# Layer norm, causal attention and block-quantised gated feed-forward, summed in parallel

A Trainium2 kernel in Tile, and a series of changes to it. Each change is traced through the code, then its result is given.

The kernel normalises 128-token tiles, projects them to queries, keys and values kept in DRAM, and runs a block-quantised gated network on the same normalised tokens. For each pair of heads, `maxima` computes row maxima and sums, and `weigh` then forms exponentials in `pr` tiles and multiplies them with the values into the PSUM tile `y`; `finish` projects the result and adds the network's part. Six PSUM banks are handed out by `Banks`, and `y` and `acc` take the other two. Generators for these jobs are interleaved by `merge`, which uses a modelled clock (`passed`, `Later`) to choose the order in which instructions are issued. Under `tc.manual_schedule` the listed engines keep that order, and tile slots with the framework's semaphores order the engines against each other.

## The inputs

The reference program's inputs, by name, type and shape:

~~~text
L0_attn_x: float32 [8, 1024, 512]
L0_attn_W_attn: float32 [512, 1536]
L0_attn_b_attn: float32 [1536]
L0_attn_W_proj: float32 [512, 512]
L0_attn_b_proj: float32 [512]
L0_ffn_w_gate: float32 [1408, 512]
L0_ffn_w_up: float32 [1408, 512]
L0_ffn_w_down: float32 [512, 1408]
~~~

## The kernel

This version passes the check below.

~~~python
import itertools
from contextlib import ExitStack
import concourse.bass as bass
import concourse.tile as tile
from concourse import mybir
from concourse.masks import make_causal_mask, make_identity
from concourse._compat import with_exitstack
F32 = mybir.dt.float32
F32R = mybir.dt.float32r
BF16 = mybir.dt.bfloat16
I32 = mybir.dt.int32
AF = mybir.ActivationFunctionType
ALU = mybir.AluOpType
AX = mybir.AxisListType
PSUM = bass.MemoryType.PSUM
DRAM = bass.MemoryType.DRAM
P = 128
HEADS = 16
BLOCK = 16
EPS = 1e-5
MASKED = -1e30
@with_exitstack
def kernel_body(
    ctx: ExitStack,
    tc: tile.TileContext,
    x: bass.AP,
    w_attn: bass.AP,
    b_attn: bass.AP,
    w_proj: bass.AP,
    b_proj: bass.AP,
    w_gate: bass.AP,
    w_up: bass.AP,
    w_down: bass.AP,
    out: bass.AP,
):
    nc = tc.nc
    B, S, D = x.shape
    I = w_gate.shape[0]
    HD = D // HEADS
    NC = D // P
    NI = I // P
    NT = S // P
    QT = 2
    QW = QT * P
    HPC = P // HD
    HU = 2
    NU = HEADS // HU
    assert NU == NT
    QG = 4
    W = QG * P
    AHEAD = 2 * NT
    LAG = 2
    LAST = NT + 2
    SOONER = 0.3
    QUEUE = 2.0
    LATE = 0.6
    SURE = 0.4
    SPREAD = 1.4
    HOP = 0.2
    TABLE = 1.3
    AHEAD_OF_OTHERS = 0.6
    SCALE = HD**-0.5
    CW = 4 * P
    chunks = [(c, min(CW, I - c)) for c in range(0, I, CW)]
    const = ctx.enter_context(tc.tile_pool(name="const", bufs=1))
    p1 = ctx.enter_context(tc.tile_pool(name="p1", bufs=1))
    p2 = ctx.enter_context(tc.tile_pool(name="p2", bufs=2))
    p3 = ctx.enter_context(tc.tile_pool(name="p3", bufs=3))
    p4 = ctx.enter_context(tc.tile_pool(name="p4", bufs=4))
    p5 = ctx.enter_context(tc.tile_pool(name="p5", bufs=5))
    p6 = ctx.enter_context(tc.tile_pool(name="p6", bufs=6))
    p8 = ctx.enter_context(tc.tile_pool(name="p8", bufs=8))
    dram = ctx.enter_context(tc.tile_pool(name="dram", bufs=6, space=DRAM))
    ps_g = ctx.enter_context(tc.tile_pool(name="ps_g", bufs=1, space=PSUM))
    ps_a = ctx.enter_context(tc.tile_pool(name="ps_a", bufs=1, space=PSUM))
    ident = const.tile([P, P], F32, name="ident")
    make_identity(nc, ident)
    mask = const.tile([P, P], F32, name="mask")
    make_causal_mask(nc, mask, mask_val=MASKED)
    power = const.tile([P, 1], F32, name="power")
    nc.gpsimd.memset(power, -0.5)
    pick_f = p2.tile([P, HPC, P], F32, name="full")
    pick = const.tile([P, HPC, P], F32R, name="pick")
    nc.gpsimd.memset(pick_f, 0.0)
    for k in range(HPC):
        nc.gpsimd.memset(pick_f[k * HD : (k + 1) * HD, k, :], 1.0)
    nc.vector.tensor_copy(pick, pick_f)
    zeros = p2.tile([P, W], F32, name="high")
    nc.gpsimd.memset(zeros, 0.0)
    shifts = []
    for k in range(2):
        sh = const.tile([P, W], F32R, name=f"shT{k}")
        nc.vector.tensor_copy(sh, zeros)
        shifts.append(sh)
    bqk = const.tile([P, 2, NC], F32, name="bqk")
    bv = const.tile([P, NC], F32, name="bv")
    bp = const.tile([P, D], F32, name="bp")
    wgT = const.tile([P, NC, I], F32, name="wgT")
    wuT = const.tile([P, NC, I], F32, name="wuT")
    wdT = const.tile([P, NI, D], F32, name="wdT")
    wa_in = w_attn.rearrange("(c p) f -> p c f", p=P)
    wp_in = w_proj.rearrange("(c p) f -> p c f", p=P)
    clock = [0.0]
    free = {"act": 0.0, "dve": 0.0, "pool": 0.0}
    table = [None]
    waiting_list = []
    def on(engine, us, after=0.0):
        free[engine] = max(free[engine], clock[0], after + HOP) + us
        return free[engine]
    def act(columns, after=0.0, function="other"):
        if function == "other":
            function = table[0]
        switch = TABLE if function != table[0] else 0.0
        table[0] = function
        return on("act", 0.17 + 0.00083 * columns + switch, after)
    def dve(us, after=0.0):
        return on("dve", us, after)
    def pool(us, after=0.0):
        return on("pool", us, after)
    class Later:
        def __init__(self, us, action):
            self.due, self.action = clock[0] + us, action
            waiting_list.append(self)
        def now(self):
            if self.action is not None:
                action, self.action = self.action, None
                action()
    def passed(us):
        end = clock[0] + us
        while True:
            due = [e for e in waiting_list if e.due <= end]
            if not due:
                break
            first = min(due, key=lambda e: e.due)
            waiting_list.remove(first)
            clock[0] = max(clock[0], first.due)
            first.now()
        clock[0] = end
    class Banks:
        def __init__(self):
            self.tiles = [ps_g.tile([P, W], F32, name=f"bank{k}") for k in range(6)]
            self.at = [0.0] * 6
            self.held = set()
        def when(self, count):
            return sorted(self.at)[count - 1] if count else 0.0
        def take(self):
            while len(self.held) == len(self.tiles):
                passed(0.2)
            k = min((k for k in range(len(self.tiles)) if k not in self.held), key=self.at.__getitem__)
            self.at[k] = float("inf")
            self.held.add(k)
            return k, self.tiles[k]
        def expect(self, k, time):
            self.at[k] = time
        def back(self, k, time):
            self.at[k] = time
            self.held.remove(k)
    banks = Banks()
    class Ring:
        def __init__(self, pool, name, src, count=None):
            self.pool, self.name, self.src, self.count = pool, name, src, count
            self.cols = itertools.cycle(range(0, src.shape[2], 2 * P))
            self.loaded, self.later = [], []
        def load_in(self, us):
            self.later.append(Later(us, self.load))
        def load(self):
            if self.count is not None:
                self.count -= 1
                if self.count < 0:
                    return
            col = next(self.cols)
            w = self.pool.tile([P, NC, 2 * P], F32, name=self.name)
            nc.sync.dma_start(out=w, in_=self.src[:, :, col : col + 2 * P])
            self.loaded.append(w)
        def take(self):
            while not self.loaded:
                self.later.pop(0).now()
            return self.loaded.pop(0)
    ring_a = Ring(p2, "wa", wa_in, (B * NT - AHEAD) // QT * 3 * D // (2 * P))
    ring_p = Ring(p1, "wp", wp_in)
    def load_biases():
        nc.sync.dma_start(out=bv, in_=b_attn[2 * D : 3 * D].rearrange("(c p) -> p c", p=P))
        nc.sync.dma_start(out=bp, in_=b_proj.partition_broadcast(P))
        wide = p1.tile([P, NC, P], F32, name="inv_y")
        nc.vector.tensor_copy(wide, bv.unsqueeze(2).broadcast_to([P, NC, P]))
        for half in range(2):
            wp = ring_p.take()
            k, bank = banks.take()
            pb = bank[:, : 2 * P]
            for c in range(NC):
                nc.tensor.matmul(pb, lhsT=wide[:, c, :], rhs=wp[:, c, :], start=(c == 0), stop=(c == NC - 1))
            cols = slice(half * 2 * P, (half + 1) * 2 * P)
            nc.vector.tensor_tensor(bp[:, cols], pb, bp[:, cols], ALU.add)
            ring_p.load()
            passed(1.8)
            banks.back(k, dve(0.4))
    running = []
    class Quantised:
        def __init__(self, src, w, xs, after=0.0):
            while len(running) > 1:
                running[0].done()
            running.append(self)
            self.out, self.end = xs, 0.0
            self.left = []
            start = max(0.0, after - clock[0])
            for wide, us, engine, action in self.operations(src, w, xs):
                us = us + wide * w / CW
                self.left.append(Later(start, lambda us=us, engine=engine, action=action: self.one(us, engine, action)))
                start += SPREAD * us
            self.expected = clock[0] + start
        def one(self, us, engine, action):
            action()
            self.end = on(engine, us, self.end)
        def ready(self):
            return self.expected if any(e.action for e in self.left) else self.end
        def wait(self):
            while self.ready() > clock[0] + 0.05:
                yield 0.0, self.ready(), 1
        def done(self):
            for entry in self.left:
                entry.now()
            if self in running:
                running.remove(self)
            return self.out
        def operations(self, src, w, xs):
            nb = w // BLOCK
            blocks = lambda a: a.rearrange("p (n e) -> p n e", e=BLOCK)
            spread = lambda a: a.unsqueeze(2).broadcast_to([P, nb, BLOCK])
            scale = p4.tile([P, CW // BLOCK], F32, name="scale")[:, :nb]
            inv = p4.tile([P, CW // BLOCK], F32, name="inv")[:, :nb]
            step = p2.tile([P, CW], F32, name="step")[:, :w]
            def scales():
                nc.vector.tensor_scalar(scale, scale, 1.0 / 6.0, 1e-12, ALU.mult, ALU.max)
                nc.vector.reciprocal(inv, scale)
                nc.vector.tensor_scalar_mul(inv, inv, 1.0 - 2.0**-24)
            def powers():
                nc.vector.tensor_scalar(
                    step.bitcast(I32), xs.bitcast(I32), 0x7F800000, None, ALU.bitwise_and
                )
                nc.vector.tensor_scalar(step, step, 1.0, 1.5 * 2.0**22, ALU.max, ALU.mult)
            return [
                (
                    0.68,
                    0.0,
                    "dve",
                    lambda: nc.vector.tensor_reduce(
                        scale, blocks(src), AX.X, ALU.max, apply_absolute_value=True
                    ),
                ),
                (0.2, 0.5, "dve", scales),
                (0.7, 0.0, "dve", lambda: nc.vector.tensor_tensor(blocks(xs), blocks(src), spread(inv), ALU.mult)),
                (0.87, 0.0, "dve", powers),
                (0.7, 0.0, "dve", lambda: nc.vector.tensor_tensor(xs, xs, step, ALU.add)),
                (0.7, 0.0, "dve", lambda: nc.vector.tensor_tensor(xs, xs, step, ALU.subtract)),
                (0.7, 0.0, "dve", lambda: nc.vector.tensor_tensor(blocks(xs), blocks(xs), spread(scale), ALU.mult)),
            ]
    def transposed(dst, src, n):
        k, bank = banks.take()
        for i in range(n):
            nc.tensor.transpose(bank[:, i * P : (i + 1) * P], src[:, i * P : (i + 1) * P], ident)
        nc.scalar.copy(dst, bank[:, : n * P].rearrange("p (n e) -> p n e", e=P))
        end = act(n * P, clock[0] + 0.11 * n)
        banks.back(k, end)
        return end
    def weights_quantised():
        pieces = []
        for src, dst in ((w_gate, wgT), (w_up, wuT), (w_down, wdT)):
            rows, cols = src.shape
            for r in range(0, rows, P):
                for c in range(0, cols, CW):
                    pieces.append((src, dst, r, c, min(CW, cols - c)))
        def load(src, dst, r, c, w):
            raw = p3.tile([P, CW], F32, name="hid")[:, :w]
            nc.sync.dma_start(out=raw, in_=src[r : r + P, c : c + w])
            return raw
        loaded = [load(*piece) for piece in pieces[:3]]
        done = []
        yield 0.0, clock[0] + 4.0, 0
        for k, piece in enumerate(pieces):
            raw = loaded.pop(0)
            done.append((piece, Quantised(raw, piece[4], raw)))
            while len(done) > (1 if k + 1 < len(pieces) else 0):
                (_, dst, r, c, w), wq = done.pop(0)
                yield from wq.wait()
                transposed(dst[:, c // P : (c + w) // P, r : r + P], wq.done(), w // P)
                if len(pieces) > k + 2:
                    loaded.append(load(*pieces[k + 2]))
                yield 0.11 * w / P, 0.0, 0, 0.5
    def load_tokens(tl):
        tl.xt = p2.tile([P, D], F32, name="xt")
        nc.sync.dma_start(out=tl.xt, in_=x[tl.b, tl.t * P : (tl.t + 1) * P, :])
    def normed(tl):
        xt = tl.xt
        stats = p4.tile([P, 6], F32, name="stats")
        mv = p4.tile([P, 2], F32, name="mv")
        rstd = p4.tile([P, 1], F32, name="rstd")
        nc.vector.bn_stats(stats, xt)
        nc.vector.bn_aggr(mv, stats)
        nc.vector.tensor_scalar_add(rstd, mv[:, 1:2], EPS)
        nc.gpsimd.tensor_tensor(rstd, rstd, power, ALU.pow)
        end = pool(0.6, dve(1.1))
        def apply():
            nc.vector.tensor_scalar(xt, xt, mv[:, 0:1], rstd, ALU.subtract, ALU.mult)
            tl.ready = dve(0.57)
            tl.xn = dram.tile([P, D], F32, name="xn_kept", bufs=AHEAD + LAG + 4)
            tl.kept = Later(tl.ready - clock[0] + 0.5, lambda: nc.sync.dma_start(out=tl.xn, in_=xt))
        tl.applied = Later(end - clock[0] + HOP, apply)
    def prepare(n):
        pair = tiles[n : n + QT]
        if pair[0].t == 0:
            batches.append(Batch())
        batch = batches[pair[0].b]
        xnT = p1.tile([P, NC, QW], F32, name="xnT")
        for i, tl in enumerate(pair):
            while tl.applied is None:
                yield 0.0, clock[0] + 0.5, 0
            tl.applied.now()
            yield 0.0, tl.ready, 1
            end = transposed(xnT[:, :, i * P : (i + 1) * P], tl.xt, NC)
            yield 0.45, 0.0, 0
            tl.kept.now()
        for i, tl in enumerate(tiles[n + QT : n + 2 * QT]):
            Later(0.5 + i, lambda tl=tl: load_tokens(tl))
            Later(6.0 + 2 * i, lambda tl=tl: normed(tl))
        yield from project(batch, xnT, pair[0].t // QT, end, n < AHEAD)
    stored = []
    def settle(entries):
        while entries:
            entries.pop(0).now()
    def quantised(tl):
        tl.kept.now()
        xs = p1.tile([P, CW], F32, name="xs")
        nc.sync.dma_start(out=xs, in_=tl.xn)
        yield 0.0, clock[0] + 5.0, 0
        xq = Quantised(xs, D, xs)
        yield from xq.wait()
        xqT = p3.tile([P, NC, P], F32, name="xqT")
        tl.there = transposed(xqT, xq.done(), NC)
        tl.xqT = xqT
        yield 0.45, 0.0, 0
    resident_a = []
    def project(batch, xnT, g, after, first):
        yield 0.0, after, 1
        for s in range(2):
            for f in range(0, NC, 2):
                if first:
                    halves = [w[:, :, :] for w in resident_a[s * NC + f : s * NC + f + 2]]
                else:
                    wa = ring_a.take()
                    halves = [wa[:, :, j * P : (j + 1) * P] for j in range(2)]
                k, bank = banks.take()
                pq = bank.rearrange("p (j t) -> p j t", j=2)
                for j in range(2):
                    for c in range(NC):
                        nc.tensor.matmul(
                            pq[:, j, :],
                            lhsT=halves[j][:, c, :],
                            rhs=xnT[:, c, :],
                            start=(c == 0),
                            stop=(c == NC - 1),
                        )
                if not first:
                    ring_a.load_in(3.44 + HOP)
                settle(stored)
                full = p2.tile([P, 2, QW], F32, name="full")
                for j in range(2):
                    nc.scalar.activation(
                        full[:, j, :],
                        pq[:, j, :],
                        AF.Identity,
                        bias=bqk[:, s, f + j : f + j + 1],
                        scale=SCALE if s == 0 else 1.0,
                    )
                    end = act(QW, clock[0] + 1.7 * (j + 1))
                banks.back(k, end)
                high = p2.tile([P, 2, QW], F32R, name="high")
                low = full.bitcast(F32R)
                def split(full=full, high=high, low=low):
                    nc.vector.tensor_copy(high, full)
                    nc.vector.tensor_tensor(low, full, high.bitcast(F32), ALU.subtract)
                    dve(1.15)
                def store(s=s, f=f, high=high, low=low):
                    for piece, part in ((0, high), (1, low)):
                        nc.sync.dma_start(
                            out=batch.qk[s, piece, f : f + 2, :, g * QW : (g + 1) * QW].rearrange("f p t -> p f t"),
                            in_=part.bitcast(F32),
                        )
                stored.append(Later(end - clock[0] - 0.3, split))
                stored.append(Later(end - clock[0] + 2.0, store))
                yield 3.44, 0.0, 1
        for f in range(0, NC, 2):
            wa = resident_a[2 * NC + f // 2] if first else ring_a.take()
            k, bank = banks.take()
            pv = bank.rearrange("p (i t) -> p i t", i=QT)
            for i in range(QT):
                for c in range(NC):
                    nc.tensor.matmul(
                        pv[:, i, :],
                        lhsT=xnT[:, c, i * P : (i + 1) * P],
                        rhs=wa[:, c, :],
                        start=(c == 0),
                        stop=(c == NC - 1),
                    )
            if not first:
                ring_a.load_in(3.44 + HOP)
            settle(stored)
            v_out = p2.tile([P, QT, 2 * P], F32, name="full")
            nc.scalar.copy(v_out, pv)
            end = act(W, clock[0] + 3.44)
            banks.back(k, end)
            def store(f=f, v_out=v_out):
                nc.sync.dma_start(
                    out=batch.v[g * QT : (g + 1) * QT, :, f * P : (f + 2) * P].rearrange("t p e -> p t e"), in_=v_out
                )
            stored.append(Later(end - clock[0] + 0.5, store))
            yield 3.44, 0.0, 1
    def load_half(un, h):
        f, r0 = un.u * HU // HPC, un.u * HU % HPC
        for name, pool, s, pieces, lst in (("qs", p5, 0, (0, 0, 1, 1), un.qs), ("ks", p6, 1, (0, 1, 0, 1), un.ks)):
            tl = pool.tile([P, HU, W], F32R, name=name)
            for g, piece in enumerate(pieces):
                nc.sync.dma_start(
                    out=tl.bitcast(F32)[g * HD : (g + 1) * HD],
                    in_=un.batch.qk[s, piece, f, r0 * HD : (r0 + HU) * HD, h * W : (h + 1) * W].rearrange(
                        "(r d) t -> d r t", d=HD
                    ),
                )
            lst.append(tl)
    def load_values(un):
        for h in range(2):
            v = p4.tile([P, QG, HU * HD], F32, name="vs")
            cols = slice(un.u * HU * HD, (un.u + 1) * HU * HD)
            nc.sync.dma_start(
                out=v, in_=un.batch.v[h * QG : (h + 1) * QG, :, cols].rearrange("t p e -> p t e")
            )
            un.vs.append(v)
    def maxima(un):
        NK = QG * HU
        neg = p2.tile([P, 3, NK], F32, name="neg")
        sums = p2.tile([P, 3, NK], F32, name="row_sums")
        older = []
        def summed(bank, sc, n, kind, k, count):
            for j in range(count):
                part = sc[:, j * n : (j + 1) * n]
                nc.scalar.activation(
                    part,
                    part,
                    AF.Exp,
                    bias=neg[:, kind, k + j : k + j + 1],
                    accum_out=sums[:, kind, k + j : k + j + 1],
                )
                end = act(n, 0.0, "exp") + 0.27
                free["act"] = end
            banks.back(bank, end)
        blocks = []
        for t in range(NT):
            for h in range(t // QG):
                blocks += [(t, h, (r,)) for r in range(HU)]
            if t % QG < 2:
                blocks.append((t, t // QG, range(HU)))
            else:
                blocks += [(t, t // QG, (r,)) for r in range(HU)]
        for t, h, heads in blocks:
            Q, i = t // QG, t % QG
            while len(un.qs) <= Q:
                yield 0.0, clock[0] + 0.5, 0
            n = W if h < Q else (i + 1) * P
            kind, k, count = Q + h, i * HU + heads[0], len(heads)
            bank, sc = banks.take()
            for j, r in enumerate(heads):
                nc.tensor.matmul(
                    sc[:, j * n : (j + 1) * n],
                    lhsT=un.qs[Q][:, r, i * P : (i + 1) * P],
                    rhs=un.ks[h][:, r, :n],
                    start=True,
                    stop=True,
                )
            cost = count * max(0.11, n * 0.000444)
            end = clock[0] + cost
            each = sc[:, : count * n].rearrange("p (r c) -> p r c", r=count)
            if h == Q:
                corner = each[:, :, n - P : n]
                nc.vector.tensor_tensor(corner, corner, mask.unsqueeze(1).broadcast_to([P, count, P]), ALU.add)
                end = dve(0.16 + 0.135 * count, end)
            nc.vector.tensor_reduce(neg[:, kind, k : k + count], each, AX.X, ALU.max, negate=True)
            end = dve(0.16 + 0.00103 * n * count, end)
            block = (bank, sc, n, kind, k, count)
            older.append(Later(end - clock[0] + LATE, lambda block=block: summed(*block)))
            banks.expect(bank, end + LATE + 0.6 + 0.4 * count)
            while len(older) > 3:
                older.pop(0).now()
            yield cost, free["dve"] - QUEUE, 1
        yield 0.0, end + LATE + 1.0, 0
        settle(older)
        least = p2.tile([P, NK], F32, name="least")
        nc.vector.tensor_tensor(least, neg[:, 1, :], neg[:, 2, :], ALU.min)
        gap = p2.tile([P, 2, NK], F32, name="gap")
        for part in range(2):
            nc.vector.tensor_tensor(gap[:, part, :], least, neg[:, 1 + part, :], ALU.subtract)
        yield 0.0, dve(0.6), 0
        nc.scalar.activation(gap, gap, AF.Exp)
        yield 0.0, act(2 * NK, 0.0, "exp"), 0
        nc.vector.tensor_tensor(sums[:, 1:, :], sums[:, 1:, :], gap, ALU.mult)
        nc.vector.tensor_tensor(sums[:, 1, :], sums[:, 1, :], sums[:, 2, :], ALU.add)
        high = p2.tile([P, 2, NK], F32R, name="neg_high")
        stat = p2.tile([P, 3, 2, HU, QG], F32, name="stat")
        by_head = lambda a: a.rearrange("p (i r) -> p r i", r=HU)
        for q, source in enumerate((neg[:, 0, :], least)):
            nc.vector.tensor_copy(high[:, q, :], source)
            nc.vector.tensor_copy(stat[:, 0, q], by_head(high.bitcast(F32)[:, q, :]))
            nc.vector.tensor_tensor(stat[:, 1, q], by_head(source), stat[:, 0, q], ALU.subtract)
            nc.vector.reciprocal(stat[:, 2, q], by_head(sums[:, q, :]))
        rows = 3 * 2 * NK
        yield 0.0, dve(2.0), 1
        bank, pt = banks.take()
        nc.tensor.transpose(pt[:rows, :P], stat.rearrange("p e q r i -> p (e q r i)"), ident)
        statT = p2.tile([rows, P], F32, name="statT")
        nc.scalar.copy(statT, pt[:rows, :P])
        end = act(P, clock[0] + 0.15)
        banks.back(bank, end)
        def store():
            un.shift = dram.tile([2, 2, HU, W], F32, name="shift_kept")
            nc.sync.dma_start(
                out=un.shift.rearrange("e q r (i p) -> (e q r i) p", p=P), in_=statT[: 2 * 2 * NK, :]
            )
            nc.sync.dma_start(
                out=un.batch.inverses[un.u].rearrange("q r (i p) -> (q r i) p", p=P), in_=statT[2 * 2 * NK :, :]
            )
            Later(3.0, load)
        def load():
            un.shT = shifts[un.n % 2]
            for q in range(2):
                for r in range(HU):
                    row = (q * HU + r) * HD
                    nc.sync.dma_start(out=un.shT.bitcast(F32)[row : row + 2, :], in_=un.shift[:, q, r, :])
            un.ready = clock[0] + 4.0
        Later(end - clock[0] + 0.5, store)
        yield 0.15, 0.0, 0
    def weigh(un):
        f, r0 = un.u * HU // HPC, un.u * HU % HPC
        emptied = 0.0
        while un.shT is None:
            yield 0.0, clock[0] + 0.5, 0
        units_begun[0] = un.n
        def loads(Q):
            if un.n + 2 < N:
                load_half(units[un.n + 2], Q)
            if un.n + 1 < N and Q == 0:
                load_values(units[un.n + 1])
        yield 0.0, un.ready, 2
        for Q in range(2):
            Later(1.0, lambda Q=Q: loads(Q))
            y = ps_a.tile([P, W], F32, name="y")
            last = (Q + 1) * QG - 1
            waiting = []
            def weighted():
                for j, r, pr, q0 in waiting:
                    h, jj = j // QG, j % QG
                    row = (j % 2 * HU + r) * HD
                    nc.tensor.matmul(
                        y[row : row + HD, q0:],
                        lhsT=un.vs[h][:, jj, r * HD : (r + 1) * HD],
                        rhs=pr[:, q0:],
                        start=(j < 2),
                        stop=(j >= last - 1),
                        skip_group_check=True,
                        tile_position=(0, row),
                    )
                return 0.3 + sum(W - q0 for _, _, _, q0 in waiting[:: 2 * HU]) * 0.0017
            ready = 0.0
            for j in range(last + 1):
                h, jj = j // QG, j % QG
                q0 = jj * P if h == Q else 0
                fresh = []
                for r in range(HU):
                    bank, w = banks.take()
                    nc.tensor.matmul(
                        w[:, q0:], lhsT=pick[:, Q * HU + r, :], rhs=un.shT[:, q0:], start=True, stop=False
                    )
                    nc.tensor.matmul(
                        w[:, q0:],
                        lhsT=un.ks[h][:, r, jj * P : (jj + 1) * P],
                        rhs=un.qs[Q][:, r, q0:],
                        start=False,
                        stop=True,
                    )
                    pr = p8.tile([P, W], F32, name="pr")
                    nc.scalar.activation(pr[:, q0:], w[:, q0:], AF.Exp)
                    cost = max(0.22, (W - q0) * 0.00089)
                    end = act(W - q0, clock[0] + cost * (r + 1), "exp")
                    banks.back(bank, end)
                    if h == Q:
                        nc.gpsimd.affine_select(
                            out=pr[:, q0 : q0 + P],
                            in_=pr[:, q0 : q0 + P],
                            compare_op=ALU.is_ge,
                            fill=0.0,
                            base=0,
                            pattern=[[1, P]],
                            channel_multiplier=-1,
                        )
                        end = pool(0.37, end)
                    if j == 1 and q0 > 0:
                        nc.gpsimd.memset(pr[:, :q0], 0.0)
                        end = pool(0.2)
                    fresh.append((j, r, pr, 0 if j < 2 else q0))
                waiting += fresh
                ready = end
                if j % QG < QG - 1:
                    yield 2 * cost, 0.0, 2
                elif j < last:
                    yield 2 * cost, max(ready, emptied), 0
                    yield weighted(), 0.0, 2
                    waiting = []
                else:
                    yield 2 * cost, 0.0, 0
            yield 0.0, max(ready, emptied), 0
            cost = weighted()
            yu = p1.tile([P, W], F32, name="yu")
            nc.scalar.copy(yu, y)
            emptied = act(W, clock[0] + cost)
            def store(Q=Q, yu=yu):
                rows = slice(r0 * HD, (r0 + HU) * HD)
                for part in range(2):
                    nc.sync.dma_start(
                        out=un.batch.y[part, f, rows, Q * W : (Q + 1) * W],
                        in_=yu[part * HU * HD : (part + 1) * HU * HD, :],
                    )
                un.batch.units_done += Q
            Later(emptied - clock[0] + 0.5, store)
            yield cost, 0.0, 2
    def network(tiles):
        emptied = [0.0]
        def turn(job):
            yield from job.hq.wait()
            job.hqT = p2.tile([P, CW // P, P], F32, name="hqT")
            job.turned = transposed(job.hqT[:, : job.w // P, :], job.hq.done(), job.w // P)
            yield 0.11 * job.w / P, 0.0, 0
        def down(job):
            tl = job.tl
            yield 0.0, max(job.turned, emptied[0] if job.i0 == 0 else 0.0), 0
            if job.i0 == 0:
                tl.acc = ps_a.tile([P, D], F32, name="acc")
                tl.xr = p3.tile([P, D], F32, name="res")
                nc.sync.dma_start(out=tl.xr, in_=x[tl.b, tl.t * P : (tl.t + 1) * P, :])
                def with_bias():
                    nc.gpsimd.tensor_tensor(tl.xr, tl.xr, bp, ALU.add)
                    pool(1.35)
                tl.biased = Later(6.0, with_bias)
            for j in range(job.w // P):
                i = job.i0 // P + j
                nc.tensor.matmul(
                    tl.acc, lhsT=job.hqT[:, j, :], rhs=wdT[:, i, :], start=(i == 0), stop=(i == NI - 1)
                )
                if i == NI - 1:
                    xr = tl.xr
                    tl.biased.now()
                    nc.vector.tensor_tensor(xr, tl.acc, xr, ALU.add)
                    emptied[0] = dve(0.7, clock[0] + 0.86)
                    tl.part = dram.tile([P, D], F32, name="part_kept", bufs=NT + 10)
                    tl.stored = Later(
                        emptied[0] - clock[0] + 1.0, lambda: nc.sync.dma_start(out=tl.part, in_=xr)
                    )
                if j % 2 == 1 or j == job.w // P - 1:
                    yield 0.86 * (j % 2 + 1), 0.0, 0
        def product(job, wT):
            while job.tl.xqT is None:
                yield 0.0, clock[0] + 1.0, 0
            yield 0.0, job.tl.there, 1
            job.bank, g = banks.take()
            job.g = g[:, : job.w]
            for c in range(NC):
                nc.tensor.matmul(
                    job.g,
                    lhsT=job.tl.xqT[:, c, :],
                    rhs=wT[:, c, job.i0 : job.i0 + job.w],
                    start=(c == 0),
                    stop=(c == NC - 1),
                )
                if c == 1:
                    yield 1.72 * job.w / CW, 0.0, 0
        def gated(job):
            job.hid = p3.tile([P, CW], F32, name="hid")[:, : job.w]
            nc.scalar.activation(job.hid, job.g, AF.Silu)
            job.gated = act(job.w, clock[0] + 1.72 * job.w / CW, "silu")
            banks.back(job.bank, job.gated)
        def hidden(job):
            nc.vector.tensor_tensor(job.hid, job.hid, job.g, ALU.mult)
            end = dve(0.7, max(job.gated, clock[0] + 1.72 * job.w / CW))
            banks.back(job.bank, end)
            job.hq = Quantised(job.hid, job.w, job.hid, end)
        def jobs():
            for tl in tiles:
                for i0, w in chunks:
                    yield Job(tl, i0, w)
        stream = jobs()
        older = []
        while True:
            pair = [job for job in (next(stream, None), next(stream, None)) if job is not None]
            if not pair and not older:
                return
            for job in pair:
                yield from product(job, wgT)
                if job is pair[-1]:
                    for each in pair:
                        gated(each)
                yield 1.72 * job.w / CW, 0.0, 0
            if older:
                yield from down(older[0])
            for k, job in enumerate(pair):
                yield from product(job, wuT)
                hidden(job)
                yield 1.72 * job.w / CW, 0.0, 0
                if k == 0 and older[1:]:
                    yield from turn(older[1])
            if older[1:]:
                if not pair:
                    yield from turn(older[1])
                yield from down(older[1])
            if pair:
                yield from turn(pair[0])
            older = pair
    resident = []
    def fetch(tl):
        t = tl.t
        cols = slice(t * P, (t + 1) * P)
        if tl.b == B - 1:
            both = p6.tile([P, 2, NC, P], F32, name="ks")
            parts = [both[:, part] for part in range(2)]
            more = p5.tile([P, 2, NC, P], F32, name="qs")
            inv, part = more[:, 0], more[:, 1].rearrange("p c t -> p (c t)")
        else:
            parts = [p1.tile([P, NC, P], F32, name=f"yT{part}") for part in range(2)]
            inv = p1.tile([P, NC, P], F32, name="inv_y")
            part = p3.tile([P, D], F32, name="res")
        for k, yT in enumerate(parts):
            nc.sync.dma_start(out=yT, in_=tl.batch.y[k, :, :, cols].rearrange("f p t -> p f t"))
        heads = tl.batch.inverses.rearrange("(f u) q r t -> q u r f t", u=HPC // HU)
        for r in range(HPC):
            nc.sync.dma_start(
                out=inv[r * HD : (r + 1) * HD],
                in_=heads[t // QG, r // HU, r % HU, :, t % QG * P : (t % QG + 1) * P].partition_broadcast(HD),
            )
        tl.stored.now()
        nc.sync.dma_start(out=part, in_=tl.part)
        tl.inputs = parts[0], parts[1], inv, part
        tl.fetched = clock[0] + 6.0
    def finish(tl):
        t = tl.t
        while tl.batch.units_done < NU or tl.stored is None:
            yield 0.0, clock[0] + 1.0, 0
        if tl.fetched is None:
            fetch(tl)
        yield 0.0, tl.fetched, 0, 1.0
        if tl.b == B - 1:
            for later in tiles[tl.n + 1 : tl.n + 3]:
                if later.stored is not None and later.fetched is None:
                    fetch(later)
        yT, more, inv, part = tl.inputs
        nc.vector.tensor_tensor(yT, yT, more, ALU.add)
        nc.vector.tensor_tensor(yT, yT, inv, ALU.mult)
        yield 0.0, dve(1.5), 1, 1.0
        for half in range(2):
            k, bank = banks.take()
            po = bank[:, : 2 * P]
            cols = slice(half * 2 * P, (half + 1) * 2 * P)
            wp = resident[half] if resident else ring_p.take()
            for c in range(NC):
                nc.tensor.matmul(po, lhsT=yT[:, c, :], rhs=wp[:, c, :], start=(c == 0), stop=(c == NC - 1))
            if not resident:
                ring_p.load_in(1.72 + HOP)
            def add(part=part, cols=cols, po=po, k=k):
                nc.vector.tensor_tensor(part[:, cols], po, part[:, cols], ALU.add)
                banks.back(k, dve(0.42))
            added = Later(1.72 + HOP, add)
            yield 1.72, 0.0 if resident else clock[0] + 6.0, 1 - half
        def store():
            added.now()
            nc.sync.dma_start(out=out[tl.b, t * P : (t + 1) * P, :], in_=part)
        Later(2.0, store)
    class Batch:
        def __init__(self):
            self.qk = dram.tile([2, 2, NC, P, S], F32, name="qk_kept")
            self.v = dram.tile([NT, P, D], F32, name="v_kept")
            self.y = dram.tile([2, NC, P, S], F32, name="y_kept")
            self.inverses = dram.tile([NU, 2, HU, W], F32, name="inv_kept")
            self.units_done = 0
    class Job:
        def __init__(self, tl, i0, w):
            self.tl, self.i0, self.w = tl, i0, w
    class Tile:
        def __init__(self, n):
            self.n, self.b, self.t = n, n // NT, n % NT
            self.part, self.stored, self.xqT, self.applied, self.fetched = None, None, None, None, None
        @property
        def batch(self):
            return batches[self.b]
    class Unit:
        def __init__(self, n):
            self.n, self.b, self.u = n, n // NU, n % NU
            self.qs, self.ks, self.vs, self.shT, self.ready = [], [], [], None, 0.0
        @property
        def batch(self):
            return batches[self.b]
    class Stream:
        def __init__(self, parts):
            self.parts, self.steps = iter(parts), iter(())
            self.at, self.ready, self.banks = 0.0, 0.0, 0
        def step(self):
            while True:
                said = next(self.steps, None)
                if said is not None:
                    break
                part = next(self.parts, None)
                if part is None:
                    return False
                self.steps, self.total, self.begin, self.length = part
                self.done = 0.0
                if self.begin > self.at:
                    self.at = self.begin
                    return True
            cost, self.ready, self.banks = said[:3]
            self.done += said[-1] if len(said) > 3 else cost
            self.at = self.begin + self.length * min(self.done / self.total, 1.0)
            passed(cost)
            return True
    def merge(live):
        start = lambda s: max(s.ready, banks.when(s.banks))
        while live:
            least = min(s.at for s in live)
            near = [s for s in live if s.at - least < AHEAD_OF_OTHERS]
            now = [s for s in near if start(s) <= clock[0] - SURE]
            now = now or [s for s in near if start(s) <= clock[0] + 0.05]
            if now:
                s = min(now, key=lambda s: s.at)
            else:
                s = min(near, key=start)
                if start(s) == float("inf"):
                    s = min(live, key=start)
                if start(s) > clock[0]:
                    passed(start(s) - clock[0])
            if not s.step():
                live.remove(s)
    def run(steps):
        merge([Stream([(steps, 1.0, 0.0, 1.0)])])
    def up_to(steps, total, over=[0.0]):
        total += over[0]
        spent = 0.0
        if steps in said_last:
            yield (0.0,) + said_last[steps]
        while spent < total:
            said = next(steps, None)
            if said is None:
                said_last.pop(steps, None)
                return
            said_last[steps] = said[1:3]
            spent += said[-1] if len(said) > 3 else said[0]
            yield said
        over[0] = total - spent
    said_last = {}
    N = B * NT
    PIECES = sum((w.shape[0] // P) * -(-w.shape[1] // CW) for w in (w_gate, w_up, w_down))
    EARLY = PIECES - 6
    tiles = [Tile(n) for n in range(N)]
    units = [Unit(n) for n in range(N)]
    batches = []
    units_begun = [-1]
    with tc.manual_schedule(
        engines={
            mybir.EngineType.PE,
            mybir.EngineType.Activation,
            mybir.EngineType.DVE,
            mybir.EngineType.Pool,
            mybir.EngineType.SP,
        }
    ):
        for tl in tiles[:QT]:
            load_tokens(tl)
        for k in range(2 * NC):
            w = p8.tile([P, NC, P], F32, name="pr")
            nc.sync.dma_start(out=w, in_=wa_in[:, :, k * P : (k + 1) * P])
            resident_a.append(w)
        nc.sync.dma_start(out=bqk, in_=b_attn[0 : 2 * D].rearrange("(s c p) -> p s c", p=P, c=NC))
        nc.vector.tensor_scalar_mul(bqk[:, 0, :], bqk[:, 0, :], SCALE)
        passed(3.0)
        for tl in tiles[:QT]:
            normed(tl)
        weights_steps = weights_quantised()
        for col in range(2 * D, 3 * D, 2 * P):
            w = p2.tile([P, NC, 2 * P], F32, name="wa")
            nc.sync.dma_start(out=w, in_=wa_in[:, :, col : col + 2 * P])
            resident_a.append(w)
        part, late = EARLY * 0.25, [0.0]
        def prepared(first, last):
            return itertools.chain(*(prepare(n) for n in range(first, last, QT)))
        merge(
            [
                Stream([(prepared(0, NT), 10.8 * NT, 0.0, 1.0)]),
                Stream([(up_to(weights_steps, part, late), part, 0.0, 1.0)]),
            ]
        )
        settle(stored)
        ring_p.load()
        for n, h in ((0, 0), (0, 1), (1, 0), (1, 1)):
            load_half(units[n], h)
        load_values(units[0])
        net = network(tiles)
        TILE = sum(4 * 1.72 * w / CW + w / P * 0.97 for _, w in chunks)
        def first_maxima():
            yield 0.0, clock[0] + 6.0, 1
            yield from maxima(units[0])
        merge(
            [
                Stream([(prepared(NT, AHEAD), 10.8 * NT, 0.0, 1.0)]),
                Stream([(up_to(weights_steps, part, late), part, 0.0, 1.0)]),
                Stream([(first_maxima(), 6.0, 0.3, 0.7)]),
            ]
        )
        ring_a.load()
        ring_a.load()
        load_biases()
        def last_weights():
            for half in range(2):
                wp = p2.tile([P, NC, 2 * P], F32, name="wa")
                nc.sync.dma_start(out=wp, in_=wp_in[:, :, half * 2 * P : (half + 1) * 2 * P])
                resident.append(wp)
            yield 0.0, 0.0, 0
        def networks():
            yield weights_steps, (PIECES - EARLY) * 0.5, 0.0, LAG
            for n in range(N):
                yield up_to(net, TILE), TILE, n + LAG, 1.0
        def preparations():
            for n in range(AHEAD, N, QT):
                yield prepared(n, n + QT), 10.8 * QT, n - AHEAD, QT
            yield last_weights(), 1.0, N - AHEAD + 1, 0.0
        merge(
            [
                Stream((weigh(un), 17.5, un.n, 1.0) for un in units),
                Stream((maxima(un), 6.0, un.n - 1 - SOONER, 1.0) for un in units[1:]),
                Stream(networks()),
                Stream((quantised(tl), 0.45, tl.n + LAG - 1, 0.5) for tl in tiles),
                Stream(preparations()),
                Stream((finish(tl), 4.5, tl.n + LAST, 1.0) for tl in tiles),
            ]
        )
        passed(100.0)
_INS = [
    "L0_attn_x",
    "L0_attn_W_attn",
    "L0_attn_b_attn",
    "L0_attn_W_proj",
    "L0_attn_b_proj",
    "L0_ffn_w_gate",
    "L0_ffn_w_up",
    "L0_ffn_w_down",
]
_OUTS = [((8, 1024, 512), "float32")]
def kernel(**inputs):
    import numpy as _np
    import concourse.bacc as _bacc
    import concourse.tile as _tile
    from concourse import mybir as _mybir
    from concourse.bass_utils import run_bass_kernel_spmd as _run
    nc = _bacc.Bacc("TRN2", target_bir_lowering=False, num_devices=1)
    arrays, args = {}, []
    for name in _INS:
        a = _np.ascontiguousarray(inputs[name])
        arrays[f"in_{name}_dram"] = a
        args.append(nc.dram_tensor(f"in_{name}_dram", a.shape, _mybir.dt.from_np(a.dtype), kind="ExternalInput").ap())
    for i, (shape, dtype) in enumerate(_OUTS):
        dt = _mybir.dt.from_np(_np.dtype(dtype))
        args.append(nc.dram_tensor(f"out_{i}_dram", shape, dt, kind="ExternalOutput").ap())
    with _tile.TileContext(nc) as tc:
        kernel_body(tc, *args)
    r = _run(nc, [arrays], core_ids=[0])
    got = tuple(r.results[0][f"out_{i}_dram"] for i in range(len(_OUTS)))
    return got[0]
~~~

## The check

Each version is built for the chip and then run in the instruction-level simulator with its race detector on. The run must end, and the outputs must be finite and agree with the reference within bounds. A version can fail by a data race (a PSUM bank conflict among them), a semaphore race, a deadlock, NaN or inf, wrong values, a read of memory that it has not written, or a refusal by the build. The simulator fills memory that was never written with NaN and refuses most reads of bytes that still belong to an earlier tile. Tile gives a tile its slot at its first write; tiles of one tag take their slots in the order in which the code first writes them, while other ready work may be reordered; a deadlock over slots is found when the kernel is built.

## Change 1, to the kernel above

~~~diff
--- before.py
+++ after.py
@@ -566,7 +566,7 @@
                         skip_group_check=True,
                         tile_position=(0, row),
                     )
-                return 0.3 + sum(W - q0 for _, _, _, q0 in waiting[:: 2 * HU]) * 0.0017
+                return 0.3 + (W - min(q0 for _, _, _, q0 in waiting)) * 0.0017
             ready = 0.0
             for j in range(last + 1):
                 h, jj = j // QG, j % QG
@@ -604,16 +604,14 @@
                         nc.gpsimd.memset(pr[:, :q0], 0.0)
                         end = pool(0.2)
                     fresh.append((j, r, pr, 0 if j < 2 else q0))
-                waiting += fresh
-                ready = end
-                if j % QG < QG - 1:
-                    yield 2 * cost, 0.0, 2
-                elif j < last:
+                if j % 2 == 0 and waiting:
                     yield 2 * cost, max(ready, emptied), 0
                     yield weighted(), 0.0, 2
                     waiting = []
                 else:
-                    yield 2 * cost, 0.0, 0
+                    yield 2 * cost, 0.0, 2 if j < last else 0
+                waiting += fresh
+                ready = end
             yield 0.0, max(ready, emptied), 0
             cost = weighted()
             yu = p1.tile([P, W], F32, name="yu")
~~~

In `weigh`, the flush of `waiting` through `weighted()` moves from every fourth `j` to every even `j`, ahead of appending `fresh`, and the cost estimate uses the smallest `q0`. Two things are to be checked: whether every `pr` tile enters `y` exactly once between its `start` and `stop` matmuls, and whether the `pr` tiles alive at once fit the eight slots of `p8`.

With `if j % 2 == 0 and waiting:`, j = 0 finds an empty list and takes the else branch; `waiting += fresh` then follows for every j. The call at j = 2 reads j = 0 and 1, at j = 4 it reads 2 and 3, at j = 6 it reads 4 and 5, and the call behind the loop reads `last - 1` and `last`. `waiting = []` follows each call inside the loop. Matmuls of one `row` are issued in rising j, with `start=(j < 2)` first and `stop=(j >= last - 1)` last. The four `row` values are four quadrants, and the Trainium skill's page "PSUM — Partial Sum Buffer" limits a start's clearing to the quadrants written. Each tile enters `y` once.

At a flush four tiles are queued and two fresh ones are written, which is six of the eight slots of `p8`. In Q = 1 the ninth write, at j = 4, comes in the code after the matmuls on j = 0, issued at j = 2, so its slot is returned without waiting on anything later.

Verdict: it passes the check.

Result: the version passed the check.

## Change 2, on top of change 1

~~~diff
--- before.py
+++ after.py
@@ -176,7 +176,7 @@
             while not self.loaded:
                 self.later.pop(0).now()
             return self.loaded.pop(0)
-    ring_a = Ring(p2, "wa", wa_in, (B * NT - AHEAD) // QT * 3 * D // (2 * P))
+    ring_a = Ring(p2, "wa", wa_in, B * NT // QT * 3 * D // (2 * P))
     ring_p = Ring(p1, "wp", wp_in)
     def load_biases():
         nc.sync.dma_start(out=bv, in_=b_attn[2 * D : 3 * D].rearrange("(c p) -> p c", p=P))
~~~

The load count given to `ring_a` no longer subtracts `AHEAD`, so the ring may issue more loads of `wa` tiles. Two things are to be checked: whether every `ring_a` load precedes the `wa` writes of `last_weights`, whose tiles stay in use until the last `finish`, and whether a `wa` tile that is loaded but never taken gives its slot back.

With D = 512, B = NT = 8 and AHEAD = 16 the limit goes from 144 to 192. The 24 pairs served by the ring take 6 tiles each, 144 in all; two `ring_a.load()` calls and one `ring_a.load_in(3.44 + HOP)` per take make 146 loads, so two tiles are never taken. The last load is due 3.64 after the last take, whose step passes 3.44. That step began at `at` = 46 + 2 · 18.1 / 21.6 = 47.68, so the `weigh` stream, stepped only within 0.6 of the least while a near stream's `start` is finite (at most four of the six banks are held without a time), stood at most at 48.28 + 1.17 / 17.5 = 48.35. `last_weights` begins at 49 and needs every stream above 48.4. `weigh` gets there only by passing more than 0.2, which fires the load. Both loads precede the `wp_in` writes.

An untaken tile has one accessor, its DMA, and its release depends on that alone. The two `wp_in` writes wait for loads that SP issued earlier, and those wait only for matmuls issued before their `load_in`. Both slots come back.

Verdict: it passes the check.

Result: the version passed the check.

## Change 3, to the kernel above

~~~diff
--- before.py
+++ after.py
@@ -613,7 +613,9 @@
                     yield weighted(), 0.0, 2
                     waiting = []
                 else:
-                    yield 2 * cost, 0.0, 0
+                    yield 2 * cost, 0.0, 2 if j < last else 0
+                waiting += fresh
+                ready = end
             yield 0.0, max(ready, emptied), 0
             cost = weighted()
             yu = p1.tile([P, W], F32, name="yu")
~~~

In `weigh`, the final branch's yield asks for two banks when `j < last`, and an append of `fresh` to `waiting` with `ready = end` is added after the branches. Two things are to be checked: whether each `pr` tile contributes to `y` exactly once, and whether no `pr` tile left in `waiting` after a `weighted()` call is needed once its `p8` slot is reused.

Each pass of the loop now runs `waiting += fresh` before the branches and again after them. The else branch is reached only with j equal to `last`, so its new third value is always 0. A tile of j ≥ 2 therefore goes into `y` twice, against sums from `maxima` that hold it once. This is wrong arithmetic, yet the build, which assigns slots, comes before any value.

Q = 0 writes eight `pr` tiles and reads them all behind the loop, which fits. In Q = 1 the flush at j = 3 empties the list, and the trailing append returns the two tiles of j = 3 to it. They keep their slots until the closing `weighted()`. j = 4, 5 and 6 write six more, so all eight slots are held when the activation of j = 7, r = 0 needs a ninth. ACT stops in its order. PE reaches the closing `weighted()` only after work that other streams issue at the two yields before it, and that work writes banks which ACT has still to read. Neither engine moves: a deadlock over `pr`.

Verdict: it deadlocks.

Result: the version deadlocked.

~~~text
DeadlockException: Deadlock detected!
Tile pr_2774 (needed by I-2775, InstActivation from kernel.py::588) is waiting for a slot of tag 'pr' (without tag= or offset=, a tile's tag is its name) of pool 'p8' (bufs=8); all of that tag's slots are held by pr_2678, pr_2682, pr_2724, pr_2729, pr_2735, pr_2740, pr_2746, pr_2751.
If the tiles on a line above must be live at the same time, raise bufs= for their tag or give some of them another tag.
  line 975, in kernel: with _tile.TileContext(nc) as tc:
~~~
